# A change to a kernel

A Trainium2 kernel in Tile for eight cores. Each change is traced through the code before it is run; then its result is given, and at the end why.

## The inputs

From the reference program:

~~~python
kernel_name = 'mk_adj_resnorm_d1_adj_r2_7db58c'
_drawn_inputs = setup_float32
def setup_float32(seed: int=0):
    np.random.seed(seed)
    _w = jnp.asarray
    def _rec_inputs():
        import jax
        import jax.numpy as jnp
        _gk = jax.random.key(0)
        x = -0.0004039 + 1 * jax.random.normal(jax.random.fold_in(_gk, 1), (64, 128, 384), jnp.float32)
        _w = (1.0 + jnp.arange(128, dtype=jnp.float32)) ** (-0.5)
        _w = _w / _w.mean()
        _pij = jnp.clip(0.015625 * _w[:, None] * _w[None, :], 0.0, 1.0)
        _a = jax.random.uniform(jax.random.fold_in(_gk, 2), (64, 128, 128)) < _pij
        _af = _a.astype(jnp.float32)
        adj = _af
        return (x, adj)
    x, adj = _rec_inputs()
    def _L0_gnn_setup():
        import jax, jax.numpy as jnp
        import numpy as np
        B, S, H, L = (32, 256, 384, 2)
        def _layer_norm(z, a, b, eps=0.001):
            mu = jnp.mean(z, axis=-1, keepdims=True)
            sigma = jnp.std(z, axis=-1, keepdims=True, ddof=1)
            return (z - mu) / (sigma + eps) * a + b
        key = jax.random.key(0)
        ks = jax.random.split(key, 6)
        hidden_state = jax.random.normal(ks[0], (B, S, H), dtype=jnp.float32)
        adjacency_matrix = (jax.random.uniform(ks[1], (B, S, S)) < 0.2).astype(jnp.float32)
        W_left = 0.05 * jax.random.normal(ks[2], (L, H, H), dtype=jnp.float32)
        W_right = 0.05 * jax.random.normal(ks[3], (L, H, H), dtype=jnp.float32)
        W_lin = 0.05 * jax.random.normal(ks[4], (L, H, H), dtype=jnp.float32)
        b_lin = jnp.zeros((L, H), dtype=jnp.float32)
        ln_a = jnp.ones((L, H), dtype=jnp.float32)
        ln_b = jnp.zeros((L, H), dtype=jnp.float32)
        return {'hidden_state': hidden_state, 'adjacency_matrix': adjacency_matrix, 'W_left': W_left, 'W_right': W_right, 'W_lin': W_lin, 'b_lin': b_lin, 'ln_a': ln_a, 'ln_b': ln_b}
    _L0_gnn_all = _L0_gnn_setup()
    _L0_gnn_in = {k: v for k, v in _L0_gnn_all.items() if k in ('W_left', 'W_right', 'W_lin', 'b_lin', 'ln_a', 'ln_b')}
    del _L0_gnn_all
    return {'x': x, 'adj': adj, 'L0_gnn_W_left': _L0_gnn_in['W_left'], 'L0_gnn_W_right': _L0_gnn_in['W_right'], 'L0_gnn_W_lin': _L0_gnn_in['W_lin'], 'L0_gnn_b_lin': _L0_gnn_in['b_lin'], 'L0_gnn_ln_a': _L0_gnn_in['ln_a'], 'L0_gnn_ln_b': _L0_gnn_in['ln_b']}
def setup_float32(seed=0):
    import zlib
    import numpy as np
    out = dict(_drawn_inputs(seed))
    spreads = {'L0_gnn_b_lin': (0.0, 0.1), 'L0_gnn_ln_a': (1.0, 0.2), 'L0_gnn_ln_b': (0.0, 0.1)}
    factors = {}
    for name, (base, spread) in spreads.items():
        noise = np.random.default_rng([zlib.crc32(name.encode()), seed]).standard_normal(out[name].shape)
        drawn = base * np.exp(spread * noise) if base else spread * noise
        out[name] = jnp.asarray(drawn.astype(out[name].dtype))
    for name, factor in factors.items():
        out[name] = (out[name] * factor).astype(out[name].dtype)
    return out
def setup_inputs():
    return {k: jnp.asarray(v).astype(jnp.bfloat16) for k, v in setup_float32(0).items()}
~~~

## The kernel

This version passes the check below.

~~~python
import math
import concourse.bass as bass
from concourse import mybir
from concourse.libnrt import PhysicalAddress, get_dma_mask_from_physical, logical_to_physical_core_id
F32 = mybir.dt.float32
BF = mybir.dt.bfloat16
ALU = mybir.AluOpType
ACT = mybir.ActivationFunctionType
ENG = mybir.EngineType
H = 384
KC = 3
G = 8
NP = 4
TEMPER = math.sqrt(float(H))
def input_shard_spec():
    ax = ("core_a", "core_b", "hbm")
    return {"x": (ax, None, None), "adj": (ax, None, None)}
def kernel(tc, ins, outs):
    nc = tc.nc
    x, adj, out = ins["x"], ins["adj"], outs[0]
    w_left, w_right, w_lin = ins["L0_gnn_W_left"], ins["L0_gnn_W_right"], ins["L0_gnn_W_lin"]
    b_lin, ln_a, ln_b = ins["L0_gnn_b_lin"], ins["L0_gnn_ln_a"], ins["L0_gnn_ln_b"]
    from contextlib import ExitStack
    with ExitStack() as es:
        const = es.enter_context(tc.tile_pool(name="const", bufs=1))
        work = es.enter_context(tc.tile_pool(name="work", bufs=2))
        psp = es.enter_context(tc.tile_pool(name="psp", bufs=2, space=bass.MemoryType.PSUM))
        psh = es.enter_context(tc.tile_pool(name="psh", bufs=2, space=bass.MemoryType.PSUM))
        psu = es.enter_context(tc.tile_pool(name="psu", bufs=1, space=bass.MemoryType.PSUM))
        psc = es.enter_context(tc.tile_pool(name="psc", bufs=2, space=bass.MemoryType.PSUM))
        pst = es.enter_context(tc.tile_pool(name="pst", bufs=1, space=bass.MemoryType.PSUM))
        wz = const.tile([128, 256], BF, name="wz")
        ident = const.tile([128, 128], BF, name="ident")
        tri = const.tile([128, 128], F32, name="tri")
        ones = const.tile([128, 1], BF, name="ones")
        row1 = const.tile([1, 128], BF, name="row1")
        cm = const.tile([128, 2, 2], F32, name="cm")
        half = const.tile([128, 2, 2], F32, name="half")
        nc.vector.memset(wz[:], 0.0)
        nc.vector.memset(ones[:], 1.0)
        nc.vector.memset(row1[:], 1.0)
        nc.vector.memset(half[:, 0], 0.5)
        nc.vector.memset(half[:, 1], -0.5)
        nc.vector.memset(cm[:, :, 0], -1.0 / (H * math.sqrt(H)))
        nc.vector.memset(cm[:, :, 1], 1.0 / H)
        nc.gpsimd.memset(ident[:], 1.0)
        nc.gpsimd.affine_select(out=ident[:], in_=ident[:], pattern=[[-1, 128]], compare_op=ALU.is_equal,
                                fill=0.0, base=0, channel_multiplier=1)
        nc.gpsimd.memset(tri[:], 1.0)
        nc.gpsimd.affine_select(out=tri[:], in_=tri[:], pattern=[[1, 128]], compare_op=ALU.is_gt,
                                fill=0.0, base=0, channel_multiplier=-1)
        xs = [const.tile([128, 2, H], BF, name=f"x{q}") for q in range(NP)]
        adjs = [const.tile([128, 2, 128], BF, name=f"adj{q}") for q in range(NP)]
        wl = [const.tile([128, KC, H], BF, name=f"wl{l}") for l in range(2)]
        wr = [const.tile([128, KC, H], BF, name=f"wr{l}") for l in range(2)]
        wn = [const.tile([128, KC, H], BF, name=f"wn{l}") for l in range(2)]
        wt = [const.tile([128, KC, H], BF, name=f"wt{l}") for l in range(2)]
        def ld_x(q):
            nc.sync.dma_start(out=xs[q][:], in_=x[2 * q:2 * q + 2].rearrange("g p h -> p g h"))
        def ld_adj(q):
            (nc.scalar if q == 0 else nc.sync).dma_start(out=adjs[q][:], in_=adj[2 * q:2 * q + 2].rearrange("g p h -> p g h"))
        def ld_w(eng, t, w, l):
            eng.dma_start(out=t[l][:], in_=w[l].rearrange("(c p) h -> p c h", p=128))
        ld_x(0)
        ld_w(nc.scalar, wl, w_left, 0)
        ld_w(nc.sync, wr, w_right, 0)
        ld_adj(0)
        ld_w(nc.sync, wn, w_lin, 0)
        ld_x(1)
        bb = const.tile([128, 2, H], BF, name="bb")
        ab1 = const.tile([128, 2, H], BF, name="ab1")
        ab0b = const.tile([128, 2, KC], BF, name="ab0b")
        ab0 = const.tile([128, 2, KC], F32, name="ab0")
        nc.gpsimd.dma_start(out=bb[:], in_=b_lin[:, :].unsqueeze(0).broadcast_to([128, 2, H]))
        ld_adj(1)
        ld_x(2)
        nc.gpsimd.dma_start(out=ab0b[:, 0, :], in_=ln_a[0].rearrange("(c p) -> p c", p=128))
        nc.gpsimd.dma_start(out=ab0b[:, 1, :], in_=ln_b[0].rearrange("(c p) -> p c", p=128))
        ld_adj(2)
        ld_w(nc.sync, wl, w_left, 1)
        ld_w(nc.sync, wr, w_right, 1)
        ld_w(nc.sync, wn, w_lin, 1)
        ld_x(3)
        ld_adj(3)
        nc.gpsimd.dma_start(out=ab1[:, 0, :], in_=ln_a[1:2].broadcast_to([128, H]))
        nc.gpsimd.dma_start(out=ab1[:, 1, :], in_=ln_b[1:2].broadcast_to([128, H]))
        bsum = const.tile([128, 2], F32, name="bsum")
        bbc = const.tile([128, 2, H], BF, name="bbc")
        junk = const.tile([128, H], BF, name="junk")
        def bias(l):
            nc.scalar.activation(out=junk[:], in_=bb[:, l, :], func=ACT.Copy, scale=1.0 / H,
                                 accum_out=bsum[:, l:l + 1])
            nc.vector.tensor_scalar(out=bbc[:, l, :], in0=bb[:, l, :], scalar1=bsum[:, l:l + 1], scalar2=None,
                                    op0=ALU.subtract)
        hT = [[const.tile([128, KC, 256], BF, name=f"hT{l}_{q}") for q in range(NP)] for l in range(2)]
        hl = [[const.tile([128, 2, 386], BF, name=f"hl{l}_{q}") for q in range(NP)] for l in range(2)]
        for l in range(2):
            for q in range(NP):
                nc.gpsimd.memset(hl[l][q][:, :, H:H + 1], 1.0)
        adjT = [const.tile([128, 2, 128], BF, name=f"adjT{q}") for q in range(NP)]
        msel = [const.tile([128, 2, 128], BF, name=f"msel{q}") for q in range(NP)]
        ot = [const.tile([128, H], BF, name=f"o{g}") for g in range(G)]
        stage = [const.tile([128, 7, H], BF, name=f"stage{g}") for g in range(G)]
        def xpose(q, first=False):
            if first:
                for k, (pool, tag) in enumerate([(pst, "pt"), (psu, "u"), (psc, "pc")]):
                    pt = pool.tile([128, 256], BF, name="pt0", tag=tag)
                    for g in range(2):
                        nc.tensor.transpose(pt[:, g * 128:(g + 1) * 128], xs[q][:, g, k * 128:(k + 1) * 128], ident[:])
                    (nc.scalar.copy if k == 1 else nc.vector.tensor_copy)(hT[0][q][:, k], pt[:])
                return
            pt = pst.tile([128, KC, 256], BF, name="pt", tag="pt")
            for k in range(KC):
                for g in range(2):
                    nc.tensor.transpose(pt[:, k, g * 128:(g + 1) * 128], xs[q][:, g, k * 128:(k + 1) * 128], ident[:])
            nc.vector.tensor_copy(hT[0][q][:], pt[:])
        def apose(q, pool, tag):
            pt = pool.tile([128, 2, 128], BF, name="pta", tag=tag)
            for g in range(2):
                nc.tensor.transpose(pt[:, g, :], adjs[q][:, g, :], ident[:])
            nc.vector.tensor_copy(adjT[q][:], pt[:])
            up = work.tile([128, 2, 128], BF, name="up")
            lo = work.tile([128, 2, 128], BF, name="lo")
            nc.gpsimd.affine_select(out=up[:], in_=adjs[q][:], pattern=[[0, 2], [1, 128]], compare_op=ALU.is_gt,
                                    fill=0.0, base=0, channel_multiplier=-1)
            nc.gpsimd.affine_select(out=lo[:], in_=adjT[q][:], pattern=[[0, 2], [-1, 128]], compare_op=ALU.is_ge,
                                    fill=0.0, base=0, channel_multiplier=1)
            nc.gpsimd.tensor_tensor(out=msel[q][:], in0=up[:], in1=lo[:], op=ALU.add)
        wms = {}
        def wmean(l, pool, tag):
            wm = const.tile([128, KC], F32, name=f"wm{l}")
            wms[l] = wm
            pm = pool.tile([128, KC], F32, name="pm", tag=tag)
            for c in range(KC):
                for k in range(KC):
                    nc.tensor.matmul(pm[:, c:c + 1], lhsT=wn[l][:, k, c * 128:(c + 1) * 128], rhs=ones[:],
                                     start=(k == 0), stop=(k == KC - 1))
            nc.scalar.activation(out=wm[:], in_=pm[:], func=ACT.Copy, scale=-1.0 / H)
        def wtr(l, c, pool, tag, act):
            wm = wms[l]
            pt = pool.tile([128, H], BF, name="ptw", tag=tag)
            for k in range(KC):
                nc.tensor.transpose(pt[:, k * 128:(k + 1) * 128], wn[l][:, k, c * 128:(c + 1) * 128], ident[:])
            if act:
                nc.scalar.activation(out=wt[l][:, c, :], in_=pt[:], func=ACT.Identity, bias=wm[:, c:c + 1])
            else:
                nc.vector.tensor_scalar(out=wt[l][:, c, :], in0=pt[:], scalar1=wm[:, c:c + 1], scalar2=None,
                                        op0=ALU.add)
        class Unit:
            def __init__(u, l, gs):
                u.l, u.gs, u.n, u.q, u.o = l, gs, len(gs), gs[0] // 2, gs[0] % 2
                u.cols = slice(u.o * 128, (u.o + u.n) * 128)
                u.gsl = slice(u.o, u.o + u.n)
        def stP(u, first=False, hook0=None, hook=None):
            l, q, n = u.l, u.q, u.n
            u.pT = work.tile([128, KC, n, 2, 128], BF, name=f"pT{n}")
            pps = {}
            order = [(c, si) for c in range(KC) for si in range(2)]
            if first:
                order = [(0, 0), (1, 0), (0, 1), (1, 1), (2, 0), (2, 1)]
            for c, si in order:
                w = (wl, wr)[si]
                if n == 2:
                    if si == 0:
                        if first and c == 2:
                            pps[c] = psc.tile([128, 2, 256], F32, name="pp2", tag="pc")
                        else:
                            pps[c] = psp.tile([128, 2, 256], F32, name="pp")
                    dst = pps[c][:, si, :]
                else:
                    if si == 0 and c != 1:
                        pps[c] = psp.tile([128, 2, 2, 128], F32, name="pp1", tag="pp")
                    dst = pps[c // 2 * 2][:, c % 2, si, :]
                for k in range(KC):
                    nc.tensor.matmul(dst, lhsT=w[l][:, k, c * 128:(c + 1) * 128], rhs=hT[l][q][:, k, u.cols],
                                     start=(k == 0), stop=(k == KC - 1))
                if si == 0:
                    continue
                if n == 2:
                    src = pps[c][:].rearrange("p s (g i) -> p s g i", g=2)
                    d = u.pT[:, c].rearrange("p g s i -> p s g i")
                    if c == 1 and l == 0:
                        nc.vector.tensor_copy(d, src)
                    else:
                        nc.scalar.copy(d, src)
                elif c == 1:
                    nc.scalar.copy(u.pT[:, 0:2, 0], pps[0][:])
                elif c == 2:
                    nc.scalar.copy(u.pT[:, 2, 0], pps[2][:, 0])
                if c == 0 and hook0 is not None:
                    hook0()
                if c == 1 and hook is not None:
                    hook()
        def stH(u, i, act=False):
            l, q, g = u.l, u.q, u.gs[i] % 2
            if i == 0:
                u.ph = {}
            ph = u.ph[i] = psh.tile([128, H], F32, name="ph")
            for k in range(KC):
                nc.tensor.matmul(ph[:], lhsT=hT[l][q][:, k, g * 128:(g + 1) * 128], rhs=wt[l][:, k, :],
                                 start=(k == 0), stop=(k == KC - 1 and not act))
            if act:
                nc.tensor.matmul(ph[:], lhsT=row1[:], rhs=bbc[0:1, l, :], start=False, stop=True)
        def evH(u, i, act=False):
            dst = hl[u.l][u.q][:, u.gs[i] % 2, 0:H]
            if act:
                nc.scalar.copy(dst, u.ph[i][:])
            else:
                nc.vector.tensor_tensor(out=dst, in0=u.ph[i][:], in1=bbc[:, u.l, :], op=ALU.add)
        def stU(u):
            n = u.n
            u.pu = psu.tile([128, n, 2, 128], F32, name=f"pu{n}", tag="u")
            for i, g in enumerate(u.gs):
                g = g % 2
                for k in range(KC):
                    nc.tensor.matmul(u.pu[:, i], lhsT=hT[u.l][u.q][:, k, g * 128:(g + 1) * 128], rhs=u.pT[:, k, i],
                                     start=(k == 0), stop=(k == KC - 1))
        def evU(u):
            n = u.n
            u.ut = work.tile([128, n, 128], F32, name=f"ut{n}")
            nc.vector.copy_predicated(out=u.pu[:, :, 0, :],
                                      mask=tri[:].bitcast(mybir.dt.uint32).unsqueeze(1).broadcast_to([128, n, 128]),
                                      data=u.pu[:, :, 1, :])
            nc.vector.tensor_tensor(out=u.ut[:], in0=u.pu[:, :, 0, :], in1=msel[u.q][:, u.gsl], op=ALU.mult)
        def evX(u):
            u.ex = work.tile([128, u.n, 128], BF, name=f"ex{u.n}")
            nc.scalar.activation(out=u.ex[:], in_=u.ut[:], func=ACT.Exp, scale=1.0 / TEMPER)
        def evE(u):
            u.eT = work.tile([128, u.n, 128], BF, name=f"eT{u.n}")
            nc.vector.tensor_tensor(out=u.eT[:], in0=u.ex[:], in1=adjT[u.q][:, u.gsl], op=ALU.mult)
        def small(name, n, *shape):
            return work.tile([128, n, *shape], F32, name=f"{name}{n}", bufs=4)
        def stC(u):
            n = u.n
            u.sm, u.sg, u.sd, u.rr = (small(x, n) for x in ("sm", "sg", "sd", "rr"))
            u.pcs = []
            for i, g in enumerate(u.gs):
                pc = psc.tile([128, H + 1], F32, name="pc", tag="pc")
                u.pcs.append(pc)
                nc.tensor.matmul(pc[:], lhsT=u.eT[:, i, :], rhs=hl[u.l][u.q][:, g % 2, 0:H + 1], start=True, stop=True)
                jk = work.tile([128, H], BF, name="jk")
                nc.scalar.activation(out=jk[:], in_=pc[:, 0:H], func=ACT.Square, scale=1.0 / math.sqrt(H - 1.0),
                                     accum_out=u.sm[:, i:i + 1])
            nc.gpsimd.tensor_tensor(out=u.sg[:], in0=u.sm[:], in1=half[:, 0, 0:n], op=ALU.pow)
        def rec(u):
            for i in range(u.n):
                nc.vector.tensor_scalar(out=u.sd[:, i:i + 1], in0=u.pcs[i][:, H:H + 1], scalar1=1e-3, scalar2=1e-13,
                                        op0=ALU.mult, op1=ALU.add)
            nc.vector.tensor_tensor(out=u.sd[:], in0=u.sd[:], in1=u.sg[:], op=ALU.add)
            nc.vector.reciprocal(u.rr[:], u.sd[:])
        def zz(u, g):
            z = work.tile([128, H], BF, name=f"z{g}")
            if g == 0:
                u.zs = [z]
                nc.vector.tensor_scalar(out=z[:], in0=u.pcs[g][:, 0:H], scalar1=u.rr[:, g:g + 1], scalar2=None,
                                        op0=ALU.mult)
            else:
                u.zs.append(z)
                nc.scalar.activation(out=z[:], in_=u.pcs[g][:, 0:H], func=ACT.Copy, scale=u.rr[:, g:g + 1])
        def stT(u):
            u.pt = pst.tile([128, KC, 256], BF, name="ptz", tag="pt")
            for k in range(KC):
                for g in range(2):
                    nc.tensor.transpose(u.pt[:, k, g * 128:(g + 1) * 128], u.zs[g][:, k * 128:(k + 1) * 128], ident[:])
        def relu(u):
            for k in range(KC):
                nc.scalar.activation(out=hT[1][u.q][:, k, :], in_=u.pt[:, k, :], func=ACT.Relu,
                                     scale=ab0[:, 0, k:k + 1], bias=ab0[:, 1, k:k + 1])
        def t1_(u, i):
            if i == 0:
                u.t, u.t2, u.y = ([work.tile([128, H], BF, name=f"{x}_{j}") for j in range(u.n)]
                                  for x in ("t1", "t2", "y"))
                u.st, u.vs, u.rs = (small(x, u.n) for x in ("st", "vs", "rs"))
                u.mn = small("mn", u.n, 2)
            nc.vector.scalar_tensor_tensor(out=u.t[i][:], in0=u.pcs[i][:, 0:H], scalar=u.rr[:, i:i + 1],
                                           in1=ab1[:, 0, :], op0=ALU.mult, op1=ALU.mult)
        def t2_(u, i, eng):
            eng.tensor_tensor(out=u.t2[i][:], in0=u.t[i][:], in1=ab1[:, 1, :], op=ALU.add)
        def y_(u):
            for i, g in enumerate(u.gs):
                nc.vector.scalar_tensor_tensor(out=u.y[i][:], in0=u.t2[i][:], scalar=0.0, in1=xs[u.q][:, g % 2, :],
                                               op0=ALU.max, op1=ALU.add, accum_out=u.st[:, i:i + 1])
            nc.vector.tensor_tensor(out=u.mn[:], in0=u.st[:].unsqueeze(2).broadcast_to([128, u.n, 2]),
                                    in1=cm[:, 0:u.n], op=ALU.mult)
        def sq2(u):
            for i in range(u.n):
                jk = work.tile([128, H], BF, name="jk2")
                nc.scalar.activation(out=jk[:], in_=u.y[i][:], func=ACT.Square, scale=1.0 / math.sqrt(H),
                                     bias=u.mn[:, i, 0:1], accum_out=u.vs[:, i:i + 1])
        def rs_(u):
            nc.gpsimd.tensor_scalar(out=u.vs[:], in0=u.vs[:], scalar1=1e-5, scalar2=None, op0=ALU.add)
            nc.gpsimd.tensor_tensor(out=u.rs[:], in0=u.vs[:], in1=half[:, 1, 0:u.n], op=ALU.pow)
        def out_(u):
            for i, g in enumerate(u.gs):
                nc.vector.tensor_scalar(out=ot[g][:], in0=u.y[i][:], scalar1=u.mn[:, i, 1:2], scalar2=u.rs[:, i:i + 1],
                                        op0=ALU.subtract, op1=ALU.mult)
        def send(cc, gi):
            for arm in tc.SwitchCoreId([ENG.Pool, ENG.SP], n=128):
                r = arm.logical % 8
                root = arm.logical - r
                ps, pd = (logical_to_physical_core_id(c, arm.node_id_4, trn_type="TRN2") for c in (arm.logical, root))
                if r == 0:
                    tot = 0
                    if gi == 0:
                        cc.wait_entry_barrier(synchronizes=[])
                    for s in range(1, 8):
                        src = logical_to_physical_core_id(root + s, arm.node_id_4, trn_type="TRN2")
                        tot += get_dma_mask_from_physical(src, ps).bit_count()
                    nc.sync.dma_start(out=out[gi], in_=ot[gi][:])
                    cc.wait_inc(cc.sems[gi], tot, acquire=[stage[gi][:]])
                    nc.sync.dma_start(out=out[8 + gi::8].rearrange("r p h -> p r h"), in_=stage[gi][:])
                else:
                    pa = PhysicalAddress.from_phys(pd, node_id=arm.node_id_4)
                    cc.remote_dma(stage[gi][:, r - 1, :], ot[gi][:], remote_sem=cc.sems[gi], pid=pa.pnc,
                                  routing_id=pa.rid, dma_engine_mask=get_dma_mask_from_physical(ps, pd))
        units = [Unit(l, [2 * q, 2 * q + 1]) for l, q in [(0, 0), (0, 1), (0, 2), (1, 0), (0, 3), (1, 1)]]
        units += [Unit(1, [g]) for g in range(4, 8)]
        with tc.collective(replica_groups=[list(range(8))], shared_outs=[s[:] for s in stage],
                           sems=G) as cc, tc.manual_schedule(
                               engines={ENG.PE, ENG.Activation, ENG.DVE, ENG.Pool, ENG.SP}):
            pw = psh.tile([128, 256], F32, name="pw", tag="ph")
            for _ in range(14):
                nc.tensor.matmul(pw[:], lhsT=wz[:, 0:128], rhs=wz[:], start=True, stop=True)
            u0 = units[0]
            xpose(0, first=True)
            stP(u0, first=True)
            apose(0, psc, "pc")
            xpose(1)
            wmean(0, psh, "ph")
            stU(u0)
            evU(u0)
            apose(1, pst, "pt")
            wtr(0, 0, psh, "ph", True)
            wtr(0, 1, psc, "pc", False)
            wtr(0, 2, psc, "pc", True)
            evX(u0)
            bias(0)
            evE(u0)
            pv = pv2 = None
            for n, cu in enumerate(units):
                l = cu.l
                nx = units[n + 1] if n + 1 < len(units) else None
                hook0 = hook = None
                if pv is not None and pv.l == 0:
                    def hook0():
                        zz(pv, 1)
                if n == 0:
                    def hook():
                        wmean(1, psu, "u")
                        xpose(2)
                elif n == 1:
                    def hook():
                        apose(2, pst, "pt")
                        wtr(1, 2, psu, "u", True)
                elif n == 2:
                    def hook():
                        xpose(3)
                elif n == 3:
                    def hook():
                        apose(3, pst, "pt")
                if nx is not None:
                    stP(nx, hook0=hook0, hook=hook)
                if n == 0:
                    for g in range(2):
                        stH(u0, g)
                        evH(u0, g)
                    wtr(1, 0, pst, "pt", True)
                if pv is not None and pv.l == 1:
                    y_(pv)
                if pv is not None and pv.l == 0:
                    stT(pv)
                stC(cu)
                single = nx is not None and nx.n == 1
                if pv2 is not None and pv2.n == 1:
                    out_(pv2)
                if single:
                    stH(nx, 0, act=True)
                    evH(nx, 0, act=True)
                if pv is not None:
                    if pv.l == 0:
                        relu(pv)
                    else:
                        sq2(pv)
                        rs_(pv)
                elif n == 0:
                    bias(1)
                    nc.vector.tensor_copy(ab0[:], ab0b[:])
                if nx is not None:
                    if not single:
                        stH(nx, 0)
                        evH(nx, 0)
                        if n == 0:
                            wtr(1, 1, pst, "pt", True)
                    stU(nx)
                    evU(nx)
                    evX(nx)
                    if not single:
                        stH(nx, 1)
                rec(cu)
                if l == 0:
                    zz(cu, 0)
                    if nx is not None:
                        evE(nx)
                        evH(nx, 1)
                else:
                    if cu.n == 2:
                        t1_(cu, 0)
                    if nx is not None:
                        evE(nx)
                    t1_(cu, cu.n - 1)
                    if nx is not None and not single:
                        evH(nx, 1)
                    for i in range(cu.n):
                        t2_(cu, i, nc.gpsimd if cu.n == 2 else nc.vector)
                if pv is not None and pv.l == 1 and pv.n == 2:
                    out_(pv)
                    for g in pv.gs:
                        send(cc, g)
                if pv2 is not None and pv2.n == 1:
                    send(cc, pv2.gs[0])
                pv2, pv = pv, cu
            y_(pv)
            sq2(pv)
            out_(pv2)
            send(cc, pv2.gs[0])
            rs_(pv)
            out_(pv)
            send(cc, pv.gs[0])
~~~

## The check

Each version is built for the chip and then run in the instruction-level simulator with its race detector on. The run must end, and the outputs must be finite and agree with the reference within bounds. A version can fail by a data race, a semaphore race, a deadlock, NaN or inf, wrong values, a read of memory that it has not written, or a refusal by the build. The simulator fills memory that was never written with NaN and refuses most reads of bytes that still belong to an earlier tile. Tile gives a tile its slot at its first write; tiles of one tag take their slots in the order in which the code first writes them, while other ready work may be reordered; a deadlock over slots is found when the kernel is built. The race detector takes semaphore waits and drains, with what follows from them, as order. Queue order serves between TensorE's matmuls and transposes, except in the row-tile case below; on another engine it does not order a compute instruction's write after an earlier compute instruction's read, whatever the distance. It also counts as data races, when nothing orders them, two engines on one PSUM bank and 32-partition quadrant, reads included; two matmuls from different row tiles of one tiling mode into one bank and quadrant; and two Pool instructions in which different Q7 cores both read or both write the same 16 partitions, the cores being counted from each operand's start partition. A wait on an engine's compute instruction covers its earlier compute instructions. Most reads of SBUF or PSUM bytes last written under another tensor's name are refused, padding included.

## Change 1, to the kernel above

~~~diff
--- before.py
+++ after.py
@@ -215,12 +215,13 @@
                 for k in range(KC):
                     nc.tensor.matmul(u.pu[:, i], lhsT=hT[u.l][u.q][:, k, g * 128:(g + 1) * 128], rhs=u.pT[:, k, i],
                                      start=(k == 0), stop=(k == KC - 1))
-        def evU(u):
+        def evS(u):
             n = u.n
             u.ut = work.tile([128, n, 128], F32, name=f"ut{n}")
             nc.vector.copy_predicated(out=u.pu[:, :, 0, :],
                                       mask=tri[:].bitcast(mybir.dt.uint32).unsqueeze(1).broadcast_to([128, n, 128]),
                                       data=u.pu[:, :, 1, :])
+        def evU(u):
             nc.vector.tensor_tensor(out=u.ut[:], in0=u.pu[:, :, 0, :], in1=msel[u.q][:, u.gsl], op=ALU.mult)
         def evX(u):
             u.ex = work.tile([128, u.n, 128], BF, name=f"ex{u.n}")
@@ -242,11 +243,13 @@
                 nc.scalar.activation(out=jk[:], in_=pc[:, 0:H], func=ACT.Square, scale=1.0 / math.sqrt(H - 1.0),
                                      accum_out=u.sm[:, i:i + 1])
             nc.gpsimd.tensor_tensor(out=u.sg[:], in0=u.sm[:], in1=half[:, 0, 0:n], op=ALU.pow)
-        def rec(u):
+        def rec_a(u):
             for i in range(u.n):
                 nc.vector.tensor_scalar(out=u.sd[:, i:i + 1], in0=u.pcs[i][:, H:H + 1], scalar1=1e-3, scalar2=1e-13,
                                         op0=ALU.mult, op1=ALU.add)
+        def rec_b(u):
             nc.vector.tensor_tensor(out=u.sd[:], in0=u.sd[:], in1=u.sg[:], op=ALU.add)
+        def rec_c(u):
             nc.vector.reciprocal(u.rr[:], u.sd[:])
         def zz(u, g):
             z = work.tile([128, H], BF, name=f"z{g}")
@@ -280,6 +283,7 @@
             for i, g in enumerate(u.gs):
                 nc.vector.scalar_tensor_tensor(out=u.y[i][:], in0=u.t2[i][:], scalar=0.0, in1=xs[u.q][:, g % 2, :],
                                                op0=ALU.max, op1=ALU.add, accum_out=u.st[:, i:i + 1])
+        def mn_(u):
             nc.vector.tensor_tensor(out=u.mn[:], in0=u.st[:].unsqueeze(2).broadcast_to([128, u.n, 2]),
                                     in1=cm[:, 0:u.n], op=ALU.mult)
         def sq2(u):
@@ -313,7 +317,7 @@
                     pa = PhysicalAddress.from_phys(pd, node_id=arm.node_id_4)
                     cc.remote_dma(stage[gi][:, r - 1, :], ot[gi][:], remote_sem=cc.sems[gi], pid=pa.pnc,
                                   routing_id=pa.rid, dma_engine_mask=get_dma_mask_from_physical(ps, pd))
-        units = [Unit(l, [2 * q, 2 * q + 1]) for l, q in [(0, 0), (0, 1), (0, 2), (1, 0), (0, 3), (1, 1)]]
+        units = [Unit(l, [2 * q, 2 * q + 1]) for l, q in [(0, 0), (0, 1), (0, 2), (1, 0), (1, 1), (0, 3)]]
         units += [Unit(1, [g]) for g in range(4, 8)]
         with tc.collective(replica_groups=[list(range(8))], shared_outs=[s[:] for s in stage],
                            sems=G) as cc, tc.manual_schedule(
@@ -328,6 +332,7 @@
             xpose(1)
             wmean(0, psh, "ph")
             stU(u0)
+            evS(u0)
             evU(u0)
             apose(1, pst, "pt")
             wtr(0, 0, psh, "ph", True)
@@ -340,22 +345,23 @@
             for n, cu in enumerate(units):
                 l = cu.l
                 nx = units[n + 1] if n + 1 < len(units) else None
+                single = nx is not None and nx.n == 1
                 hook0 = hook = None
                 if pv is not None and pv.l == 0:
                     def hook0():
                         zz(pv, 1)
                 if n == 0:
                     def hook():
-                        wmean(1, psu, "u")
                         xpose(2)
                 elif n == 1:
                     def hook():
                         apose(2, pst, "pt")
-                        wtr(1, 2, psu, "u", True)
+                        wmean(1, psu, "u")
                 elif n == 2:
                     def hook():
+                        wtr(1, 2, psu, "u", True)
                         xpose(3)
-                elif n == 3:
+                elif n == 4:
                     def hook():
                         apose(3, pst, "pt")
                 if nx is not None:
@@ -364,65 +370,90 @@
                     for g in range(2):
                         stH(u0, g)
                         evH(u0, g)
-                    wtr(1, 0, pst, "pt", True)
-                if pv is not None and pv.l == 1:
+                    stU(nx)
+                if pv is not None and pv.l == 1 and not (single and pv.n == 1):
                     y_(pv)
+                    mn_(pv)
                 if pv is not None and pv.l == 0:
                     stT(pv)
+                if pv is not None and pv.l == 0 and single:
+                    relu(pv)
+                if pv2 is not None and pv2.l == 1 and single:
+                    sq2(pv2)
                 stC(cu)
-                single = nx is not None and nx.n == 1
-                if pv2 is not None and pv2.n == 1:
-                    out_(pv2)
+                if pv2 is not None and pv2.l == 1 and single:
+                    rs_(pv2)
                 if single:
                     stH(nx, 0, act=True)
                     evH(nx, 0, act=True)
-                if pv is not None:
+                elif nx is not None:
+                    stH(nx, 0)
+                    evH(nx, 0)
+                if pv is not None and not single and nx is not None:
                     if pv.l == 0:
                         relu(pv)
                     else:
                         sq2(pv)
                         rs_(pv)
-                elif n == 0:
+                if nx is not None:
+                    if n != 0:
+                        stU(nx)
+                    evS(nx)
+                    rec_a(cu)
+                    evU(nx)
+                    evX(nx)
+                    rec_b(cu)
+                    if not single:
+                        stH(nx, 1)
+                        evH(nx, 1)
+                    elif pv is not None and pv.l == 1 and pv.n == 1:
+                        y_(pv)
+                    rec_c(cu)
+                    if l == 0:
+                        zz(cu, 0)
+                        evE(nx)
+                    else:
+                        if cu.n == 2:
+                            t1_(cu, 0)
+                        evE(nx)
+                        t1_(cu, cu.n - 1)
+                        for i in range(cu.n):
+                            t2_(cu, i, nc.gpsimd)
+                    if single and pv is not None and pv.l == 1 and pv.n == 1:
+                        mn_(pv)
+                    if pv is not None and pv.l == 1 and not single:
+                        out_(pv)
+                        for g in pv.gs:
+                            send(cc, g)
+                    if pv2 is not None and pv2.l == 1 and single:
+                        out_(pv2)
+                        for g in pv2.gs:
+                            send(cc, g)
+                if n == 1:
+                    wtr(1, 0, pst, "pt", True)
+                    wtr(1, 1, psu, "u", False)
                     bias(1)
                     nc.vector.tensor_copy(ab0[:], ab0b[:])
                 if nx is not None:
-                    if not single:
-                        stH(nx, 0)
-                        evH(nx, 0)
-                        if n == 0:
-                            wtr(1, 1, pst, "pt", True)
-                    stU(nx)
-                    evU(nx)
-                    evX(nx)
-                    if not single:
-                        stH(nx, 1)
-                rec(cu)
-                if l == 0:
-                    zz(cu, 0)
-                    if nx is not None:
-                        evE(nx)
-                        evH(nx, 1)
-                else:
-                    if cu.n == 2:
-                        t1_(cu, 0)
-                    if nx is not None:
-                        evE(nx)
-                    t1_(cu, cu.n - 1)
-                    if nx is not None and not single:
-                        evH(nx, 1)
-                    for i in range(cu.n):
-                        t2_(cu, i, nc.gpsimd if cu.n == 2 else nc.vector)
-                if pv is not None and pv.l == 1 and pv.n == 2:
-                    out_(pv)
-                    for g in pv.gs:
-                        send(cc, g)
-                if pv2 is not None and pv2.n == 1:
-                    send(cc, pv2.gs[0])
-                pv2, pv = pv, cu
+                    pv2, pv = pv, cu
             y_(pv)
-            sq2(pv)
+            mn_(pv)
+            rec_a(cu)
+            rec_b(cu)
+            rec_c(cu)
+            t1_(cu, 0)
+            t2_(cu, 0, nc.vector)
+            y_(cu)
+            sq2(pv2)
+            rs_(pv2)
             out_(pv2)
             send(cc, pv2.gs[0])
+            mn_(cu)
+            sq2(pv)
             rs_(pv)
             out_(pv)
             send(cc, pv.gs[0])
+            sq2(cu)
+            rs_(cu)
+            out_(cu)
+            send(cc, cu.gs[0])
~~~

### Trace

1. The hunks in order.
 - `evU` splits into `evS` (creates `u.ut`, `copy_predicated` on `u.pu`) and `evU` (multiply by `msel`).
 - `rec` splits into `rec_a`, `rec_b`, `rec_c` on `u.sd`, `u.sg`, `u.rr`.
 - `mn_` leaves `y_`; it writes `u.mn` from `u.st`.
 - `units` swaps entries 4 and 5: u4 becomes (1, q1), u5 becomes (0, q3).
 - The preamble calls `evS(u0)` before `evU(u0)`.
 - `single` is computed at the top of the trip. `wmean(1)` moves to the n=1 hook, `wtr(1,2)` to the n=2 hook, `apose(3)` to the n=4 hook.
 - The loop body is reordered. `wtr(1,0)`, `wtr(1,1)`, `bias(1)` and the `ab0` copy move to the end of trip n=1. `wtr(1,1)` now uses tag "u" on DVE.
 - The singles' `y_`, `sq2`, `rs_`, `out_` and `send` are staggered. The rotation `pv2, pv = pv, cu` runs only if `nx` exists.
 - The tail finishes three units: `pv2`, `pv`, `cu`.

2. Unit table: u0 (0,q0), u1 (0,q1), u2 (0,q2), u3 (1,q0), u4 (1,q1), u5 (0,q3), u6 to u9 = (1,[4]), (1,[5]), (1,[6]), (1,[7]). Does each layer-1 unit find `hT[1][q]` written? `relu(pv)` runs at n=1 (u0), n=2 (u1), n=3 (u2) and n=6 (u5, under `single`). Each comes one or more trips after its writer, so these reads close.

3. Layer-0 inputs for u5: `stP(u5)` runs at n=4 and reads `hT[0][3]`, written by `xpose(3)` in the n=2 hook. `adjT[3]` and `msel[3]` come from `apose(3)` in the n=4 hook, ahead of `evU(u5)` in that trip. Closed.

4. Layer-1 weights: `wms[1]` is set by `wmean(1, psu, "u")` in the n=1 hook. `wtr(1,0)` and `wtr(1,1)` follow at the end of n=1 and `wtr(1,2)` inside `stP(u3)` at n=2. The first reader is `stH(u3, 0)` at n=2, after all three. `bbc[:, 1]` is written by `bias(1)` at the end of n=1 and first read by `evH(u3, 0)` at n=2. Both close.

5. The moved `ab0` copy: who reads `ab0`, and when? The only readers are the lines of `relu`: `scale=ab0[:, 0, k:k + 1], bias=ab0[:, 1, k:k + 1]`. The only writer is `nc.vector.tensor_copy(ab0[:], ab0b[:])`; the DMAs write `ab0b`, which is another tile.

6. Trip n=0 by hand: `pv` is None, so no `relu`. Before the change the branch `elif n == 0:` copied `ab0` here. That branch is gone, and the new guard `if n == 1:` is false. Trip n=0 ends with `pv = u0` and `ab0` unwritten.

7. Trip n=1 by hand: `cu = u1`, `nx = u2` with n=2, so `single` is False; `pv = u0` with l=0. `hook0` runs `zz(u0,1)`, then `stT(u0)`, `stC(u1)`, `stH(u2,0)` and `evH(u2,0)`. Then `if pv is not None and not single and nx is not None:` holds and `pv.l == 0` calls `relu(u0)`. That issues three activations reading `ab0`. The copy stands further down the same trip, under `if n == 1:`. In code order the read precedes every write of that tile.

8. Could scheduling rescue it? Dependencies follow code order, so the later copy is a write after a read and waits for `relu(u0)`; nothing makes the activation wait for the copy. `ab0` comes from the bufs=1 `const` pool under its own name, so no earlier write exists. A tile gets its slot at its first write, and here there is none before the read. At best the bytes are the simulator's NaN fill. This is certain on every schedule.

9. The split `evS`/`evU`: `evS(nx)` and `evU(nx)` both run under `if nx is not None`, with `stU(nx)` earlier in the trip (for n=0, in the `if n == 0` block). Between them stands only `rec_a(cu)`, which reads `u.pcs[i][:, H:H + 1]` and writes `u.sd`. Its inputs were written by `stC(cu)`. `rec_b` needs `u.sg` from the Pool `pow` in `stC`. No fault there.

10. Staggered singles: for n=8, `pv = u7`, `pv2 = u6`. `sq2(u6)`, `rs_(u6)`, then `y_(u7)`, `mn_(u7)`, `out_(u6)`. Tag `y_0` in `work` (bufs=2) then holds u6 and u7, two slots.

11. Trip n=9 and the tail: `nx` is None, so `y_(u8)` and `mn_(u8)` run in the loop, taking the slot u6 released. No rotation follows, so the tail sees `pv2 = u7`, `pv = u8`, `cu = u9`. It repeats `y_(pv)` on u8's own tile, with the same values, then reaches `y_(cu)`, the first write of u9's `y_0`. Are two slots enough? u7's `y_0` is still read by `sq2(pv2)` and `out_(pv2)`, both written after `y_(cu)`, and u8's is read by `out_(pv)`. Three tiles of one tag are live over two slots. `out_(pv2)` stands behind `y_(cu)` on DVE, which `tc.manual_schedule` lists, so if that keeps DVE's order the third write waits for a reader queued behind it. This is a second fault, a slot cycle at the end of the kernel.

12. Weighing. Two faults stand. The slot cycle over `y_0` depends on DVE keeping the written order and lies in the tail. The read of `ab0` in `relu(u0)` at n=1 ahead of its only write needs no assumption about order and is met far earlier in the code. The forecast is a read of memory never written; a deadlock report from the build is the nearest alternative.

Verdict before the run: it reads memory that it has not written, or goes out of bounds (chance of passing: 2 in 100).

### Result

The version deadlocked.

~~~text
concourse.bass_interp.DeadlockException: Deadlock detected!
Tile y_0_2293 (needed by I-2300, InstTensorScalarPtr from kernel.py::284) is waiting for a slot of tag 'y_0' (without tag= or offset=, a tile's tag is its name) of pool 'work' (bufs=2); all of that tag's slots are held by y_0_2038, y_0_2105.
If the tiles on a line above must be live at the same time, raise bufs= for their tag or give some of them another tag.
Core 0, ins I-2305, InstTensorScalarPtr from kernel.py::299 deadlocked waiting for instruction I-2300, InstTensorScalarPtr from kernel.py::284 to start in instruction I-2305
Core 0, ins I-2306, BassTileSwitchBlock from kernel.py::302 deadlocked waiting for instruction I-2305, InstTensorScalarPtr from kernel.py::299 to complete in instruction I-2306
Core 0, ins I-2467, InstTensorTensor from kernel.py::287 deadlocked waiting for instruction I-2300, InstTensorScalarPtr from kernel.py::284 to complete in instruction I-2467
Core 0, ins I-2467, InstTensorTensor from kernel.py::287 deadlocked waiting for instruction I-2305, InstTensorScalarPtr from kernel.py::299 to start in instruction I-2467
Core 0, ins I-2470, InstTensorScalarPtr from kernel.py::295 deadlocked waiting for instruction I-2306, BassTileSwitchBlock from kernel.py::302 to start in instruction I-2470
Core 0, ins I-2471, InstTensorTensor from kernel.py::296 deadlocked waiting for instruction I-2470, InstTensorScalarPtr from kernel.py::295 to complete in instruction I-2471
Core 0, ins I-2472, InstTensorScalarPtr from kernel.py::299 deadlocked waiting for instruction I-2471, InstTensorTensor from kernel.py::296 to complete in instruction I-2472
Core 0, ins I-2472, InstTensorScalarPtr from kernel.py::299 deadlocked waiting for instruction I-2467, InstTensorTensor from kernel.py::287 to start in instruction I-2472
Core 0, ins I-2473, BassTileSwitchBlock from kernel.py::302 deadlocked waiting for instruction I-2472, InstTensorScalarPtr from kernel.py::299 to complete in instruction I-2473
[cut]
~~~

## Trying a fix

Step 11 found it: I-2300 is `y_(cu)`, y_0_2038 and y_0_2105 belong to u7 and u8, and I-2305 is `out_(pv2)`. Step 8's `ab0` read needs its copy earlier. Trip 5 also repeats `sq2`, `rs_`, `out_` and `send` for u3, finished in trip 4.

~~~diff
--- before.py
+++ after.py
@@ -379,8 +379,8 @@
                 if pv is not None and pv.l == 0 and single:
                     relu(pv)
-                if pv2 is not None and pv2.l == 1 and single:
+                if pv2 is not None and pv2.l == 1 and single and n > 5:
                     sq2(pv2)
                 stC(cu)
-                if pv2 is not None and pv2.l == 1 and single:
+                if pv2 is not None and pv2.l == 1 and single and n > 5:
                     rs_(pv2)
                 if single:
@@ -426,17 +426,16 @@
                         for g in pv.gs:
                             send(cc, g)
-                    if pv2 is not None and pv2.l == 1 and single:
+                    if pv2 is not None and pv2.l == 1 and single and n > 5:
                         out_(pv2)
                         for g in pv2.gs:
                             send(cc, g)
+                if n == 0:
+                    nc.vector.tensor_copy(ab0[:], ab0b[:])
                 if n == 1:
                     wtr(1, 0, pst, "pt", True)
                     wtr(1, 1, psu, "u", False)
                     bias(1)
-                    nc.vector.tensor_copy(ab0[:], ab0b[:])
                 if nx is not None:
                     pv2, pv = pv, cu
-            y_(pv)
-            mn_(pv)
             rec_a(cu)
             rec_b(cu)
@@ -444,9 +443,9 @@
             t1_(cu, 0)
             t2_(cu, 0, nc.vector)
-            y_(cu)
             sq2(pv2)
             rs_(pv2)
             out_(pv2)
             send(cc, pv2.gs[0])
+            y_(cu)
             mn_(cu)
             sq2(pv)
~~~

With `out_(pv2)` ahead of `y_(cu)`, u7's slot is free for u9, and two slots suffice. The `ab0` copy at the end of trip 0 precedes `relu(u0)`. With `n > 5`, groups 0 and 1 go out in trip 4, 2 and 3 in trip 6, 4 in trip 8, and 5 to 7 in the tail, each once. No tile is added. A race that the deadlock hid remains the main risk, but a small one. Chance of passing: 87 in 100.

The patched version passed the check.

The passing run, which was not on a chip, confirms the four edits together; none was tested alone, so the `ab0` and `n > 5` hunks are not proven needed. The patch cures the deadlock and drops the tail's repeated `y_(pv)` and `mn_(pv)`. It gives up `y_(cu)` ahead of u7's `sq2`, `rs_`, `out_` and `send` in the tail. A third slot for `y_0` is the other place to mend.

## Why change 1 failed

A tile takes its slot at its first write, as the check states, and holds it until its last reader is done. Under `tc.manual_schedule`, which lists `ENG.DVE`, the written order holds on DVE. If every slot that a first write there could take still has a reader queued behind that write, neither can run. Here `y_(cu)` is the write, and `out_(pv2)` and `out_(pv)` are the readers.

Before the change never more than two `y_0` tiles were live: `out_(pv2)` for u7 stood in trip n=9, ahead of the tail's `y_` of u9.

On a chip. The build stops while the instructions are being ordered, so no program exists and nothing reaches a chip.

The trace in hindsight. Step 11 found the cycle, yet step 12 ranked it second. It called the cycle dependent on DVE keeping the written order, although `tc.manual_schedule` is printed with `ENG.DVE` in its engines, and it ranked by position in the code. The check says that a slot deadlock is found when the kernel is built, so it precedes any NaN or unwritten read in the simulator.

The `ab0` reasoning of steps 5 to 8 stands by the code, but no run showed that fault: the build stopped before it, and the patched version copies `ab0` at the end of trip n=0.

Step 2 names trip n=5 only for `stP(u6)`, and no step followed the finishing calls there. In that trip `single` is true and `pv2` is u3, already finished and sent at n=4 by the `not single` branch, so outputs 0 and 1 would have been sent twice. So step 12's count of two faults is short by one. No run showed this either; the patched version rules it out with `n > 5`.

To carry over. When a change staggers a unit's last steps under a manual schedule, count the live tiles of each tag at every first write, the tail included, and check that a slot is unused, or that at least one slot has no reader that is queued behind that write on its engine or otherwise waits for it; if every slot has such a reader, the build deadlocks. Rank such a slot cycle above faults that only the simulator can see, because the build stops first.
